# A change to a kernel

A Trainium2 kernel in raw Bass. Each change is traced through the code before it is run; then its result is given, and at the end why.

## The inputs

From the reference program:

~~~python
kernel_name = 'mk_dlrm_tower_d1_rec_r8_0ed058'
~~~

The reference program's inputs, by name, type and shape:

~~~text
dense_ctx: float32 [1024, 16]
ids: int32 [1024, 40]
tbl_0: float32 [12500, 16]
tbl_1: float32 [1000, 16]
tbl_2: float32 [1250, 16]
tbl_3: float32 [1000, 16]
tbl_4: float32 [12500, 16]
tbl_5: float32 [12500, 16]
tbl_6: float32 [12500, 16]
tbl_7: float32 [1000, 16]
tbl_8: float32 [1000, 16]
tbl_9: float32 [12500, 16]
tbl_10: float32 [1250, 16]
tbl_11: float32 [1250, 16]
tbl_12: float32 [1000, 16]
tbl_13: float32 [1000, 16]
tbl_14: float32 [1000, 16]
tbl_15: float32 [125000, 16]
tbl_16: float32 [125000, 16]
tbl_17: float32 [1000, 16]
tbl_18: float32 [1250, 16]
tbl_19: float32 [1000, 16]
tbl_20: float32 [1000, 16]
tbl_21: float32 [125000, 16]
tbl_22: float32 [125000, 16]
tbl_23: float32 [1250, 16]
tbl_24: float32 [12500, 16]
tbl_25: float32 [1000, 16]
tbl_26: float32 [1000, 16]
tbl_27: float32 [12500, 16]
tbl_28: float32 [12500, 16]
tbl_29: float32 [1250, 16]
tbl_30: float32 [1250, 16]
tbl_31: float32 [12500, 16]
tbl_32: float32 [1250, 16]
tbl_33: float32 [12500, 16]
tbl_34: float32 [125000, 16]
tbl_35: float32 [1250, 16]
tbl_36: float32 [12500, 16]
tbl_37: float32 [125000, 16]
tbl_38: float32 [125000, 16]
tbl_39: float32 [125000, 16]
W_top1: float32 [400, 512]
b_top1: float32 [512]
W_top2: float32 [512, 256]
b_top2: float32 [256]
W_top3: float32 [256, 1]
L0_rec_k0: float32 [128, 40, 40]
L0_rec_k1: float32 [128, 128, 40]
L0_rec_k2: float32 [128, 128, 40]
~~~

## The kernel

This version passes the check below. Parts that the changes do not touch are left out, as marked.

~~~python
from contextlib import ExitStack
import numpy as np
import concourse.bass as bass
from concourse import mybir
B, M, D, H = 1024, 40, 16, 128
TILE_B, GROUP_B, CHUNK_B = 128, 32, 8
TILES = B // TILE_B
GROUPS = TILE_B // GROUP_B
CHUNKS = GROUP_B // CHUNK_B
TILE_CHUNKS = GROUPS * CHUNKS
NG = GROUP_B * D
NC = CHUNK_B * D
# ... lines 13 to 20 stand in the diff
PR = REP * M
BLOCKS = (M // 2 + 1) // REP
GM = M + 1
TABLES = M
# ... lines 25 to 31 stand in the diff
    f32, f32r, i32 = mybir.dt.float32, mybir.dt.float32r, mybir.dt.int32
    ALU, ACT, AX = mybir.AluOpType, mybir.ActivationFunctionType, mybir.AxisListType
    ctx = ExitStack()
    with ctx:
        def sb(name, shape, dt=f32):
            return ctx.enter_context(nc.sbuf_tensor(name, shape, dt))
        def sem(name):
            return ctx.enter_context(nc.semaphore(name))
# ... lines 40 to 46 stand in the diff
        w0L = sb("w0L", [PR, BLOCKS, H], f32r)
        k1H = sb("k1H", [H, M * H], f32r)
        k1L = sb("k1L", [H, M * H], f32r)
        k2 = sb("k2", [H, M, H])
        w1 = sb("w1", [H, 3, 512])
        w1d = sb("w1d", [D, 512])
        b1 = sb("b1", [128, 4])
        w2 = sb("w2", [128, 4, 256])
        b2 = sb("b2", [128, 2])
# ... lines 56 to 63 stand in the diff
        prodL = sb("prodL", [PR, 2, NG], f32r)
        xH = sb("xH", [H, NG], f32r)
        xL = sb("xL", [H, NG], f32r)
# ... lines 67 to 88 stand in the diff
        rows_used = sem("rows_used")
        sel_ready = sem("sel_ready")
        w0_sum = sem("w0_sum")
        w0_high = sem("w0_high")
        k_ready = sem("k_ready")
        prep_ps = sem("prep_ps")
        prep_high = sem("prep_high")
        prep_low = sem("prep_low")
        eT_ready = sem("eT_ready")
        rep_ps = sem("rep_ps")
        rep_ready = sem("rep_ready")
        shift_ps = sem("shift_ps")
        prod_ready = sem("prod_ready")
        prodH_ready = sem("prodH_ready")
        prodL_ready = sem("prodL_ready")
# ... lines 104 to 133 stand in the diff
                    if at == s:
                        what()
                bank_work(s)
            for at, what in others:
                if at >= GSTEPS:
                    what()
        def all_tiles(eng, tile):
            tile(0, True, False)
            with eng.Fori(1, TILES - 1) as t:
                tile(t, False, False)
            tile(TILES - 1, False, True)
        @block.sync
        def _(sp):
            sp.dma_start(idx[:, :], ids[0:TILE_B, :]).then_inc(idx_in, 16)
            sp.dma_start(ident[:, :], ident_in).then_inc(consts_in, 16)
            sp.dma_start(sel_raw[:, :], sel_in).then_inc(consts_in, 16)
            sp.dma_start(mask[:, :], mask_in).then_inc(consts_in, 16)
            sp.dma_start(w0a, k0a_in).then_inc(w0_in, 16)
            sp.dma_start(w0b, k0b_in).then_inc(w0_in, 16)
            sp.dma_start(k1raw, k1_in).then_inc(k1_loaded, 16)
            sp.dma_start(k2[:, :, :], k2_in).then_inc(tail_in, 16)
            sp.dma_start(w1[:, :, :], w1_in).then_inc(tail_in, 16)
            sp.dma_start(w1d[:, :], w1d_in).then_inc(tail_in, 16)
            sp.dma_start(b1[:, :], b1_in).then_inc(tail_in, 16)
            sp.dma_start(w2[:, :, :], w2_in).then_inc(tail_in, 16)
# ... lines 159 to 167 stand in the diff
        @block.gpsimd
        def _(pool):
            pool.sem_inc(add_done, CREDIT_ADD)
            def gather(f):
                pool.indirect_dma_start(rows[:, f, :], None, tables[f],
                                        bass.IndirectOffsetOnAxis(idx[:, f:f + 1], 0)
                                        ).then_inc(gathered, 16)
# ... lines 175 to 231 stand in the diff
            dve.sem_inc(x2_ready, CREDIT_ONE)
            dve.memset(eHL[:, :, :].bitcast(f32), 0.0).then_inc(sel_ready, 1)
            dve.wait_ge(consts_in, 48)
            dve.tensor_copy(sel[:, :], sel_raw[:, :]).then_inc(sel_ready, 1)
            dve.wait_ge(w0_in, 32)
            dve.tensor_tensor(w0a, w0a, w0b, ALU.add).then_inc(w0_sum, 1)
            dve.wait_ge(w0_high, 1)
            dve.tensor_tensor(w0L[:, :, :].rearrange("p j h -> p (j h)"), w0a,
                              w0H[:, :, :].rearrange("p j h -> p (j h)").bitcast(f32),
                              ALU.subtract).then_inc(k_ready, 1)
            dve.wait_ge(w0_high, 2)
            dve.tensor_tensor(k1L[:, :], k1raw, k1H[:, :].bitcast(f32),
# ... lines 244 to 250 stand in the diff
            def product(S, j):
                dve.wait_ge(shift_ps, BLOCKS * S + j + 1)
                if j == 0:
                    dve.wait_ge(rep_ready, S + 1)
# ... lines 255 to 261 stand in the diff
                dve.wait_ge(prod_used, BLOCKS * S + max(j - 1, 0))
                dve.tensor_tensor(prodL[:, j % 2, :], prod[:, j % 2, :],
                                  prodH[:, j % 2, :].bitcast(f32),
                                  ALU.subtract).then_inc(prodL_ready, 1)
            def x_low(S, part_):
                lo, hi = ((0, 3 * NC), (3 * NC, NG))[part_]
                dve.wait_ge(xH_ready, 2 * S + part_ + 1)
                if part_:
                    dve.tensor_reduce(z1[:, bass.ds(S * GROUP_B, GROUP_B)],
                                      pX1[:, :].rearrange("h (b d) -> h b d", d=D),
                                      AX.X, ALU.add)
# ... lines 273 to 297 stand in the diff
                            dve.tensor_scalar(acc, y_q, scalar, None,
                                              ALU.mult).then_inc(stt_done, 1)
                        else:
                            dve.wait_ge(stt_done, STTS * C + u - 1 + CREDIT_STT)
                            dve.scalar_tensor_tensor(acc, y_q, scalar, acc, ALU.mult,
                                                     ALU.add).then_inc(stt_done, 1)
# ... lines 304 to 325 stand in the diff
                if j < BLOCKS:
                    product(0, j)
                if j:
                    product_l(0, j - 1)
# ... lines 330 to 335 stand in the diff
            act.preload_act_table(ACT.Relu)
            act.wait_ge(w0_sum, 1)
            act.activation(w0H[:, :, :].rearrange("p j h -> p (j h)"), w0a,
                           ACT.Copy).then_inc(w0_high, 1)
            act.wait_ge(k1_loaded, 16)
            act.activation(k1H[:, :], k1raw, ACT.Copy).then_inc(w0_high, 1)
            def prep_h(T, r):
# ... lines 343 to 358 stand in the diff
                act.activation(prodH[:, j % 2, :], prod[:, j % 2, :],
                               ACT.Copy).then_inc(prodH_ready, 1)
            def x_high(S, part_):
                lo, hi = ((0, 3 * NC), (3 * NC, NG))[part_]
                act.wait_ge(prod_used, BLOCKS * (S + 1))
                act.activation(xH[:, lo:hi], pX1[:, lo:hi], ACT.Copy).then_inc(xH_ready, 1)
            def copy_G(C, T, ch):
                act.wait_ge(g_ps, C + 1 + CREDIT_ONE)
                dst = G[:, bass.ds(T % 2, 1), :, ch * CHUNK_B:(ch + 1) * CHUNK_B]
                act.activation(dst.rearrange("h one m b -> h (one b) m"),
                               pG[:, 0:CHUNK_B * GM].rearrange("h (b m) -> h b m", m=GM),
                               ACT.Copy).then_inc(g_copied, 1)
            def copy_z2(T):
# ... lines 372 to 424 stand in the diff
            prep_eT(0, 1)
            rep(0)
            for j in range(BLOCKS):
# ... lines 428 to 436 stand in the diff
            for half in range(2):
                for o in range(4):
                    n += 1
                    act.wait_ge(mlp_ps, n)
                    act.activation(h1[:, o, :], banks[(n - 1) % 4][:, :], ACT.Relu,
                                   bias=b1[:, o:o + 1]).then_inc(mlp_act, 1)
                for o in range(2):
                    n += 1
                    act.wait_ge(mlp_ps, n)
                    act.activation(h2[:, o, :], banks[(n - 1) % 4][:, :], ACT.Relu,
                                   bias=b2[:, o:o + 1]).then_inc(mlp_act, 1)
                n += 1
                act.wait_ge(mlp_ps, n)
                act.activation(y[:, half * 512:(half + 1) * 512], banks[(n - 1) % 4][0:1, :],
                               ACT.Copy).then_inc(mlp_act, 1)
        @block.tensor
# ... lines 453 to 467 stand in the diff
                                      ident[:, :], start=True, stop=True)
                    a.then_inc(prep_ps, 1)
                    if r == 3:
                        pe.wait_ge(prep_ps, 6 * T + 4)
                        pe.sem_inc(rows_used, 1)
                else:
                    for q in range(TILE_CHUNKS // 2):
                        c = (r - 4) * (TILE_CHUNKS // 2) + q
                        a = pe.matmul(ps[:, q * M:(q + 1) * M],
                                      eHL[:, c * CHUNK_B:(c + 1) * CHUNK_B, :].rearrange(
                                          "k b d -> k (b d)"),
                                      sel[:, 8 * PR:8 * PR + M], start=True, stop=True)
                    a.then_inc(prep_ps, 1)
            def e_group(g):
                return eHL[:, g * GROUP_B:(g + 1) * GROUP_B, :].rearrange("k b d -> k (b d)")
            def replicate(S, g, prepT):
# ... lines 484 to 498 stand in the diff
                if j == 0:
                    pe.wait_ge(xL_ready, 2 * S)
                pe.matmul(pX1[:, :], w0H[:, j, :], prodH[:, j % 2, :], start=j == 0, stop=False)
# ... lines 502 to 565 stand in the diff
                    pe.wait_ge(sel_ready, 2)
                prep(0, r)
# ... lines 568 to 586 stand in the diff
                done = 7 * half
                for o in range(4):
                    oc = slice(o * 128, (o + 1) * 128)
                    ps = Y[n % 4]
                    if n >= 4:
                        pe.wait_ge(mlp_act, n - 3)
                    pe.matmul(ps[:, :], w1[:, 0, oc], z1[:, b], start=True, stop=False)
                    pe.matmul(ps[:, :], w1[:, 1, oc], z2[:, b], start=False, stop=False)
                    pe.matmul(ps[:, :], w1[:, 2, oc], z3[:, b], start=False, stop=False)
                    pe.matmul(ps[:, :], w1d[:, oc], dense[:, b], start=False,
                              stop=True).then_inc(mlp_ps, 1)
                    n += 1
                for o in range(2):
                    pe.wait_ge(mlp_act, done + 4)
                    for k in range(4):
                        a = pe.matmul(Y[n % 4][:, :], w2[:, k, o * 128:(o + 1) * 128],
# ... lines 603 to 606 left out
                for k in range(2):
                    a = pe.matmul(Y[n % 4][0:1, :], w3[:, k:k + 1], h2[:, k, :],
# ... lines 609 to 611 left out
def _constants():
    sel = np.zeros((EK, 8 * PR + M), np.float32)
    for q in range(8):
        for r in range(REP):
            shift = 0 if q == 0 else REP * (q - 1) + r
            for a in range(M):
                for base in (0, LO):
                    sel[base + (a + shift) % M, q * PR + r * M + a] = 1.0
    for m in range(M):
        sel[m, 8 * PR + m] = sel[LO + m, 8 * PR + m] = 1.0
    mask = (np.arange(128)[:, None] // D == np.arange(CHUNK_B)[None, :]).astype(np.float32)
    return np.eye(128, dtype=np.float32), sel, mask
def kernel(**inputs):
    import concourse.bacc as bacc
    from concourse.bass_utils import run_bass_kernel_spmd
    x = {k: np.asarray(v) for k, v in inputs.items()}
    ident, sel, mask = _constants()
    k0 = x["L0_rec_k0"]
    a = np.arange(M)
    k0a = np.zeros((BLOCKS, REP, M, H), np.float32)
    k0b = np.zeros((BLOCKS, REP, M, H), np.float32)
    for s in range(BLOCKS * REP):
# ... lines 634 to 636 left out
    def by_row(k):
        return np.ascontiguousarray(k.transpose(1, 2, 0, 3).reshape(PR, BLOCKS * H))
    arrays = {
        "ids": x["ids"],
        **{f"tbl_{f}": x[f"tbl_{f}"] for f in range(TABLES)},
        "ident": ident, "sel": sel, "mask": mask,
        "k0a": by_row(k0a), "k0b": by_row(k0b),
        "k1": x["L0_rec_k1"].transpose(1, 2, 0).reshape(H, M * H),
        "k2": x["L0_rec_k2"].transpose(1, 2, 0),
        "w1": x["W_top1"][0:3 * H].reshape(3, H, 512).transpose(1, 0, 2),
        "w1d": x["W_top1"][3 * H:],
# ... lines 648 to 653 left out
    arrays = {f"in_{k}": np.ascontiguousarray(v) for k, v in arrays.items()}
# ... lines 655 to 658 left out
    names = ("ident", "sel", "mask", "k0a", "k0b", "k1", "k2", "w1", "w1d", "b1", "w2", "b2",
             "w3", "dense")
    build(nc, aps["in_ids"], [aps[f"in_tbl_{f}"] for f in range(TABLES)],
# ... lines 662 to 664 left out
~~~

## The check

Each version is built for the chip and then run in the instruction-level simulator with its race detector on. The run must end, and the outputs must be finite and agree with the reference within bounds. A version can fail by a data race, a semaphore race, a deadlock, NaN or inf, wrong values, a read of memory that it has not written, or a refusal by the build. The simulator fills memory that was never written with NaN and refuses most reads of bytes that still belong to an earlier tile.

## Change 1, to the kernel above

~~~diff
--- before.py
+++ after.py
@@ -13,8 +13,12 @@
 BANK_M = 512 // H
 STEPS = M // BANK_M
 GSTEPS = STEPS * CHUNKS
-HALF = STEPS // 2
-STTS = HALF * BANK_M
+DVE_STEPS = (0, 3, 5, 8)
+ACT_STEPS = (1, 2, 4, 6, 7, 9)
+NDVE, NACT = len(DVE_STEPS), len(ACT_STEPS)
+STTS = NDVE * BANK_M
+ADDS = NACT - 1
+RING = 4
 LO = 64
 EK = LO + M
 REP = 3
@@ -25,7 +29,7 @@
 PARTIALS = BANK_M + 2
 CREDIT_STT = 2 * BANK_M
 CREDIT_ACT = 2
-CREDIT_ADD = 4
+CREDIT_ADD = 3
 CREDIT_ONE = 1
 def build(nc, ids, tables, ident_in, sel_in, mask_in, k0a_in, k0b_in, k1_in, k2_in, w1_in, w1d_in,
           b1_in, w2_in, b2_in, w3_in, dense_in, out):
@@ -40,7 +44,6 @@
         idx = sb("idx", [TILE_B, M], i32)
         rows = sb("rows", [TILE_B, M, D])
         ident = sb("ident", [128, 128])
-        sel_raw = sb("sel_raw", [EK, 8 * PR + M])
         sel = sb("sel", [EK, 8 * PR + M], f32r)
         mask = sb("mask", [128, CHUNK_B])
         w0H = sb("w0H", [PR, BLOCKS, H], f32r)
@@ -56,8 +59,8 @@
         w3 = sb("w3", [128, 2])
         dense = sb("dense", [D, B])
         eHL = sb("eHL", [EK, TILE_B, D], f32r)
-        eT = sb("eT", [128, 2 * TILE_CHUNKS * M])
-        eTc = sb("eTc", [128, 2, M])
+        eT = sb("eT", [128, TILE_CHUNKS, M])
+        eTg = sb("eTg", [128, 2, CHUNKS, M])
         eRep = sb("eRep", [PR, NG])
         prod = sb("prod", [PR, 2, NG])
         prodH = sb("prodH", [PR, 2, NG], f32r)
@@ -67,22 +70,26 @@
         scaled = sb("scaled", [128, 4, BANK_M * H])
         part = sb("part", [128, 2, PARTIALS, H])
         x2 = sb("x2", [128, 2, H])
-        eBlk = sb("eBlk", [128, 2, CHUNK_B, GM])
+        eBlk = sb("eBlk", [128, 2, CHUNKS, CHUNK_B, GM])
         G = sb("G", [H, 2, GM, TILE_B])
         z1 = sb("z1", [H, B])
         z2 = sb("z2", [H, B])
         z3 = sb("z3", [H, B])
+        z3p = sb("z3p", [H, 3, TILE_B])
         y = sb("y", [1, B])
         Gflat = G[:, :, :, :].rearrange("p a m b -> p (a m b)")
         k1raw = Gflat[:, 0:M * H]
         w0a = Gflat[0:PR, M * H:M * H + BLOCKS * H]
         w0b = Gflat[0:PR, M * H + BLOCKS * H:M * H + 2 * BLOCKS * H]
+        sel_raw = Gflat[0:EK, M * H + 2 * BLOCKS * H:M * H + 2 * BLOCKS * H + 8 * PR + M]
         h1 = scaled
-        h2 = sb("h2", [128, 2, 512])
+        h2 = part[:, :, :, :].rearrange("p s a h -> p (s a h)")[:, 0:2 * 512].rearrange(
+            "p (c n) -> p c n", c=2)
         def bank(name):
             return ctx.enter_context(nc.psum_tensor(name, [128, 512], f32))
-        Y = [bank(f"Y{i}") for i in range(4)]
-        pSel, pZ, pX1, pG = bank("pSel"), bank("pZ"), bank("pX1"), bank("pG")
+        Y = [bank(f"Y{i}") for i in range(RING)]
+        pSel = [bank("pSel0"), bank("pSel1")]
+        pX1, pG = bank("pX1"), bank("pG")
         idx_in, consts_in, w0_in, k1_loaded, tail_in = map(
             sem, ("idx_in", "consts_in", "w0_in", "k1_loaded", "tail_in"))
         gathered = sem("gathered")
@@ -104,30 +111,41 @@
         prod_used = sem("prod_used")
         xH_ready = sem("xH_ready")
         xL_ready = sem("xL_ready")
-        y_even = sem("y_even")
-        y_odd = sem("y_odd")
+        y_dve = sem("y_dve")
+        y_act = sem("y_act")
         stt_done = sem("stt_done")
         act_done = sem("act_done")
         add_done = sem("add_done")
         x2_ready = sem("x2_ready")
-        eTc_ready = sem("eTc_ready")
-        eBlk_ready = sem("eBlk_ready")
+        eTg_in = [sem("eTg_in0"), sem("eTg_in1")]
+        eBlk_in = [sem("eBlk_in0"), sem("eBlk_in1")]
         g_ps = sem("g_ps")
         g_copied = sem("g_copied")
         z3_ps = sem("z3_ps")
-        z_copied = sem("z_copied")
-        mask_set = sem("mask_set")
+        z3_copied = sem("z3_copied")
+        z3_ready = sem("z3_ready")
+        z2_ready = sem("z2_ready")
+        blk_clear = sem("blk_clear")
         mlp_ps = sem("mlp_ps")
         mlp_act = sem("mlp_act")
         stored = sem("stored")
         block = ctx.enter_context(nc.Block())
         def sel_m(q):
             return sel[:, q * PR:(q + 1) * PR]
-        def eT_at(T, ch):
-            return (T % 2) * (TILE_CHUNKS * M) + ch * M
-        def layer1_times(prep):
-            rep, first, gap = (13, 15, 3) if prep else (2, 4, 4)
-            return rep, [first + gap * j for j in range(BLOCKS)]
+        SHIFT_AT = [2 + 7 * j // 2 for j in range(BLOCKS)]
+        PRODUCT, HIGH, LOW, ADD = 3, 5, 6, 10
+        PREP_AT = (25, 26, 30, 31, 36, 37)
+        Z3_AT = ((0, 22), (0, 32), (1, 2))
+        Z3_M = (0, 13, 26, M)
+        def wait_bank_free(pe, S, s):
+            c, i = divmod(s - RING, STEPS)
+            C = S * CHUNKS + c
+            if i in DVE_STEPS:
+                pe.wait_ge(stt_done, BANK_M * (NDVE * C + DVE_STEPS.index(i) + 1) + CREDIT_STT)
+            else:
+                pe.wait_ge(act_done, NACT * C + ACT_STEPS.index(i) + 1 + CREDIT_ACT)
+        def group_count(T, g):
+            return T * (GROUPS // 2) + g // 2 + 1
         def in_steps(bank_work, others):
             for s in range(GSTEPS):
                 for at, what in others:
@@ -159,9 +177,35 @@
             sp.dma_start(b2[:, :], b2_in).then_inc(tail_in, 16)
             sp.dma_start(w3[:, :], w3_in).then_inc(tail_in, 16)
             sp.dma_start(dense[:, :], dense_in).then_inc(tail_in, 16)
-            with sp.Fori(1, TILES) as t:
-                sp.wait_ge(rows_used, t)
-                sp.dma_start(idx[:, :], ids[bass.ds(t * TILE_B, TILE_B), :]).then_inc(idx_in, 16)
+            def next_indices(T):
+                sp.wait_ge(rows_used, T)
+                sp.dma_start(idx[:, :], ids[bass.ds(T * TILE_B, TILE_B), :]).then_inc(idx_in, 16)
+            def scalars_of(T, g):
+                S = T * GROUPS + g
+                if g == 0:
+                    sp.wait_ge(eT_ready, 2 * (T + 1))
+                if not (isinstance(T, int) and S < 2):
+                    sp.wait_ge(stt_done, STTS * CHUNKS * (S - 1) + CREDIT_STT)
+                    sp.wait_ge(act_done, NACT * CHUNKS * (S - 1) + CREDIT_ACT)
+                    sp.wait_ge(g_ps, CHUNKS * (S - 1) + CREDIT_ONE)
+                src = eT[:, g * CHUNKS:(g + 1) * CHUNKS, :]
+                sp.dma_start(eTg[:, g % 2, :, :], src).then_inc(eTg_in[g % 2], 16)
+                for b in range(CHUNK_B):
+                    n = slice(b * D, (b + 1) * D)
+                    sp.dma_start(eBlk[n, g % 2, :, b, 0:M],
+                                 eT[n, g * CHUNKS:(g + 1) * CHUNKS, :]).then_inc(eBlk_in[g % 2], 16)
+            next_indices(1)
+            sp.wait_ge(blk_clear, 3)
+            for g in range(GROUPS):
+                scalars_of(0, g)
+            next_indices(2)
+            with sp.Fori(1, TILES - 2) as T:
+                for g in range(GROUPS):
+                    scalars_of(T, g)
+                next_indices(T + 2)
+            with sp.Fori(TILES - 2, TILES) as T:
+                for g in range(GROUPS):
+                    scalars_of(T, g)
             sp.wait_ge(mlp_act, 14)
             sp.dma_start(out.rearrange("b one -> one b"), y[:, :]).then_inc(stored, 16)
             sp.wait_ge(stored, 16)
@@ -175,57 +219,51 @@
             pool.wait_ge(idx_in, 16)
             for f in range(TABLES):
                 gather(f)
+            pool.memset(eBlk[:, :, :, :, :], 0.0).then_inc(blk_clear, 1)
+            pool.wait_ge(blk_clear, 1)
             pool.wait_ge(consts_in, 48)
             for slot in range(2):
-                pool.tensor_copy(eBlk[:, slot, :, M], mask[:, :]).then_inc(mask_set, 1)
-            def scalars_of(C, T, ch, slot):
-                pool.wait_ge(eT_ready, 2 * T + 2)
-                pool.wait_ge(stt_done, STTS * (C - 1) + CREDIT_STT)
-                pool.wait_ge(act_done, HALF * (C - 1) + CREDIT_ACT)
-                at = eT_at(T, ch)
-                pool.tensor_copy(eTc[:, slot, :], eT[:, bass.ds(at, M)]).then_inc(eTc_ready, 1)
-                pool.wait_ge(eTc_ready, C + 1)
-                pool.wait_ge(g_ps, C)
-                pool.tensor_tensor(
-                    eBlk[:, slot, :, 0:M], mask[:, :, None].to_broadcast([128, CHUNK_B, M]),
-                    eTc[:, slot, None, :].to_broadcast([128, CHUNK_B, M]),
-                    ALU.mult).then_inc(eBlk_ready, 1)
-            def first_scalars():
-                pool.wait_ge(eT_ready, 2)
-                pool.tensor_copy(eTc[:, 0, :], eT[:, 0:M]).then_inc(eTc_ready, 1)
-                pool.tensor_tensor(
-                    eBlk[:, 0, :, 0:M], mask[:, :, None].to_broadcast([128, CHUNK_B, M]),
-                    eT[:, None, 0:M].to_broadcast([128, CHUNK_B, M]), ALU.mult
-                ).then_inc(eBlk_ready, 1)
-            def tile(T, first, last):
-                fields = list(range(TABLES))
+                pool.tensor_copy(eBlk[:, slot, :, :, M],
+                                 mask[:, None, :].to_broadcast([128, CHUNKS, CHUNK_B])
+                                 ).then_inc(blk_clear, 1)
+            early, late = TILE_CHUNKS - CHUNKS, 10
+            ahead = [3] * CHUNKS
+            behind = [3] * 8 + [2] * 2
+            assert sum(ahead) + sum(behind) == TABLES
+            fields = {}
+            f = 0
+            for ch, n in [*zip(range(early, TILE_CHUNKS), ahead), *zip(range(late), behind)]:
+                fields[ch] = list(range(f, f + n))
+                f += n
+            def tile(T, gather_next, gather_after):
                 for ch in range(TILE_CHUNKS):
                     C = T * TILE_CHUNKS + ch
-                    slot = ch % 2
-                    acc = part[:, slot, 0:BANK_M, :].rearrange("p a h -> p (a h)")
-                    if ch == 0 and not last:
-                        pool.wait_ge(idx_in, 16 * (T + 2))
-                    for i in range(1, HALF):
-                        k = ch * HALF + i
-                        pool.wait_ge(act_done, HALF * C + i + 1 + CREDIT_ACT)
+                    acc = part[:, ch % 2, 0:BANK_M, :].rearrange("p a h -> p (a h)")
+                    due = list(fields.get(ch, ())) if (gather_after if ch >= early
+                                                       else gather_next) else []
+                    if ch == early and due:
+                        pool.wait_ge(idx_in, 16 * (T + 3))
+                    for i in range(1, NACT):
+                        k = ch * NACT + i
+                        pool.wait_ge(act_done, NACT * C + i + 1 + CREDIT_ACT)
                         if i == 1:
                             pool.wait_ge(x2_ready, C)
                             a, b_ = scaled[:, (k - 1) % 4, :], scaled[:, k % 4, :]
                         else:
-                            pool.wait_ge(add_done, 4 * C + (i - 1) + CREDIT_ADD)
+                            pool.wait_ge(add_done, ADDS * C + (i - 1) + CREDIT_ADD)
                             a, b_ = acc, scaled[:, k % 4, :]
                         pool.tensor_tensor(acc, a, b_, ALU.add).then_inc(add_done, 1)
-                        if i == 2 and not (last and ch == TILE_CHUNKS - 1):
-                            nxt = ch + 1
-                            if nxt < TILE_CHUNKS:
-                                scalars_of(C + 1, T, nxt, 1 - slot)
-                            else:
-                                scalars_of(C + 1, T + 1, 0, 1 - slot)
-                        if not last and fields and (i != 2 or ch < CHUNKS):
-                            gather(fields.pop(0))
-                assert last or not fields
-            first_scalars()
-            all_tiles(pool, tile)
+                        if due and i in (1, 3, 5):
+                            gather(due.pop(0))
+            pool.wait_ge(idx_in, 32)
+            for ch in range(early, TILE_CHUNKS):
+                for f in fields[ch]:
+                    gather(f)
+            tile(0, True, True)
+            with pool.Fori(1, TILES - 2) as T:
+                tile(T, True, True)
+            tile(TILES - 2, True, False)
+            tile(TILES - 1, False, False)
         @block.vector
         def _(dve):
             dve.sem_inc(stt_done, CREDIT_STT)
@@ -244,7 +282,7 @@
                               ALU.subtract).then_inc(k_ready, 1)
             def prep_l(T, r):
                 dve.wait_ge(prep_high, 4 * T + r + 1)
-                src = (pSel if r % 2 == 0 else pZ)[0:M, :].rearrange("m (d b) -> m b d", d=4)
+                src = pSel[r % 2][0:M, :].rearrange("m (d b) -> m b d", d=4)
                 dve.tensor_tensor(eHL[LO:EK, :, 4 * r:4 * r + 4], src,
                                   eHL[0:M, :, 4 * r:4 * r + 4].bitcast(f32),
                                   ALU.subtract).then_inc(prep_low, 1)
@@ -255,7 +293,7 @@
                 used = BLOCKS * S + max(j - 1, 0)
                 dve.wait_ge(prodH_ready, used)
                 dve.wait_ge(prodL_ready, used)
-                dve.tensor_tensor(prod[:, j % 2, :], pSel[0:PR, :], eRep[:, :],
+                dve.tensor_tensor(prod[:, j % 2, :], pSel[(j + 1) % 2][0:PR, :], eRep[:, :],
                                   ALU.mult).then_inc(prod_ready, 1)
             def product_l(S, j):
                 dve.wait_ge(prodH_ready, BLOCKS * S + j + 1)
@@ -273,25 +311,32 @@
                 dve.tensor_tensor(xL[:, lo:hi], pX1[:, lo:hi], xH[:, lo:hi].bitcast(f32),
                                   ALU.subtract).then_inc(xL_ready, 1)
             def sum_x2(C, slot):
-                dve.wait_ge(add_done, 4 * C + 4 + CREDIT_ADD)
+                dve.wait_ge(add_done, ADDS * (C + 1) + CREDIT_ADD)
                 dve.wait_ge(stt_done, STTS * (C + 1) + CREDIT_STT)
                 dve.wait_ge(g_ps, C)
                 dve.tensor_reduce(x2[:, slot, :], part[:, slot, :, :].rearrange("p a h -> p h a"),
                                   AX.X, ALU.add).then_inc(x2_ready, 1)
-            def group(T, g, nxt, prep, first):
+            def sum_z3(T):
+                dve.wait_ge(z3_copied, 3 * (T + 1))
+                dve.tensor_reduce(z3[:, bass.ds(T * TILE_B, TILE_B)],
+                                  z3p[:, :, :].rearrange("h a b -> h b a"), AX.X,
+                                  ALU.add).then_inc(z3_ready, 1)
+            def group(T, g, nxt, prep, first, zero):
                 S = T * GROUPS + g
                 def bank_work(s):
-                    if s % 2:
+                    c, i = divmod(s, STEPS)
+                    if i not in DVE_STEPS:
                         return
-                    c, i = divmod(s, STEPS)
                     C = S * CHUNKS + c
-                    if i == 0:
-                        dve.wait_ge(eTc_ready, C + 1)
+                    k = DVE_STEPS.index(i)
+                    if s == 0:
+                        dve.wait_ge(eTg_in[g % 2], 16 * group_count(T, g))
+                    if k == 0:
                         dve.wait_ge(x2_ready, C)
-                    dve.wait_ge(y_even, S * (GSTEPS // 2) + s // 2 + 1)
+                    dve.wait_ge(y_dve, NDVE * C + k + 1)
                     for q in range(BANK_M):
-                        u = (i // 2) * BANK_M + q
-                        scalar = eTc[:, c % 2, i * BANK_M + q:i * BANK_M + q + 1]
+                        u = k * BANK_M + q
+                        scalar = eTg[:, g % 2, c, i * BANK_M + q:i * BANK_M + q + 1]
                         y_q = Y[s % 4][:, q * H:(q + 1) * H]
                         acc = part[:, c % 2, BANK_M + u % 2, :]
                         if u < 2:
@@ -304,22 +349,23 @@
                 others = [(3, lambda: x_low(S, 1))]
                 for c in range(CHUNKS):
                     if not (first and c == 0):
-                        others.append((c * STEPS + 7, lambda c=c: sum_x2(
+                        others.append((c * STEPS + 6, lambda c=c: sum_x2(
                             S * CHUNKS + c - 1, (c + 1) % 2)))
                 if prep:
-                    for r, at in enumerate((3, 4, 7, 8)):
-                        others.append((at, lambda r=r: prep_l(T + 1, r)))
+                    for r in range(4):
+                        others.append((PREP_AT[r] + 3, lambda r=r: prep_l(T + 1, r)))
+                if g == 1 and not zero:
+                    others.append((10, lambda: sum_z3(T - 1)))
                 if nxt:
-                    _, times = layer1_times(prep)
-                    for j, at in enumerate(times):
-                        others.append((at + 1, lambda j=j: product(S + 1, j)))
-                        others.append((at + 3, lambda j=j: product_l(S + 1, j)))
-                    others.append((max(times[-1] + 7, 37), lambda: x_low(S + 1, 0)))
+                    for j, at in enumerate(SHIFT_AT):
+                        others.append((at + PRODUCT, lambda j=j: product(S + 1, j)))
+                        others.append((at + LOW, lambda j=j: product_l(S + 1, j)))
+                    others.append((35, lambda: x_low(S + 1, 0)))
                 in_steps(bank_work, others)
             def tile(T, first, last):
                 for g in range(GROUPS):
                     end = g == GROUPS - 1
-                    group(T, g, not (last and end), end and not last, first and g == 0)
+                    group(T, g, not (last and end), g == 2 and not last, first and g == 0, first)
             for r in range(4):
                 prep_l(0, r)
             for j in range(BLOCKS + 1):
@@ -330,6 +376,7 @@
             x_low(0, 0)
             all_tiles(dve, tile)
             sum_x2(TILES * TILE_CHUNKS - 1, 1)
+            sum_z3(TILES - 1)
         @block.scalar
         def _(act):
             act.sem_inc(act_done, CREDIT_ACT)
@@ -343,16 +390,20 @@
                 act.wait_ge(prep_ps, 6 * T + r + 1)
                 if isinstance(T, int) and T == 0:
                     act.wait_ge(sel_ready, 1)
-                src = (pSel if r % 2 == 0 else pZ)[0:M, :].rearrange("m (d b) -> m b d", d=4)
+                src = pSel[r % 2][0:M, :].rearrange("m (d b) -> m b d", d=4)
                 act.activation(eHL[0:M, :, 4 * r:4 * r + 4], src, ACT.Copy).then_inc(prep_high, 1)
             def prep_eT(T, r):
                 act.wait_ge(prep_ps, 6 * T + 4 + r + 1)
-                n = TILE_CHUNKS * M // 2
-                act.activation(eT[:, bass.ds(eT_at(T, 0) + r * n, n)],
-                               (pSel if r == 0 else pZ)[:, 0:n], ACT.Copy).then_inc(eT_ready, 1)
+                if r == 0 and not (isinstance(T, int) and T == 0):
+                    act.wait_ge(eTg_in[1], 16 * (GROUPS // 2) * T)
+                    act.wait_ge(eBlk_in[0], 16 * CHUNK_B * (GROUPS // 2) * T)
+                    act.wait_ge(eBlk_in[1], 16 * CHUNK_B * (GROUPS // 2) * T)
+                half = TILE_CHUNKS // 2
+                act.activation(eT[:, r * half:(r + 1) * half, :].rearrange("n c m -> n (c m)"),
+                               pSel[r][:, 0:half * M], ACT.Copy).then_inc(eT_ready, 1)
             def rep(S):
                 act.wait_ge(rep_ps, S + 1)
-                act.activation(eRep[:, :], pSel[0:PR, :], ACT.Copy).then_inc(rep_ready, 1)
+                act.activation(eRep[:, :], pSel[0][0:PR, :], ACT.Copy).then_inc(rep_ready, 1)
             def product_h(S, j):
                 act.wait_ge(prod_ready, BLOCKS * S + j + 1)
                 act.wait_ge(prod_used, BLOCKS * S + max(j - 1, 0))
@@ -372,53 +423,55 @@
                 act.wait_ge(g_copied, TILE_CHUNKS * (T + 1))
                 act.activation(z2[:, bass.ds(T * TILE_B, TILE_B)],
                                G[:, bass.ds(T % 2, 1), M, :].rearrange("h one b -> h (one b)"),
-                               ACT.Copy)
-            def copy_z3(T):
-                act.wait_ge(z3_ps, T + 1)
-                act.activation(z3[:, bass.ds(T * TILE_B, TILE_B)], pZ[:, 0:TILE_B],
-                               ACT.Copy).then_inc(z_copied, 1)
-            def group(T, g, nxt, prep, first):
+                               ACT.Copy).then_inc(z2_ready, 1)
+            def copy_z3(T, w):
+                act.wait_ge(z3_ps, 3 * T + w + 1)
+                if w == 0 and not (isinstance(T, int) and T == 0):
+                    act.wait_ge(z3_ready, T)
+                act.activation(z3p[:, w, :], pG[:, 0:TILE_B], ACT.Copy).then_inc(z3_copied, 1)
+            def group(T, g, nxt, prep, first, zero):
                 S = T * GROUPS + g
                 def bank_work(s):
-                    if s % 2 == 0:
+                    c, i = divmod(s, STEPS)
+                    if i not in ACT_STEPS:
                         return
-                    c, i = divmod(s, STEPS)
                     C = S * CHUNKS + c
-                    k = s // 2
-                    if i == 1:
-                        act.wait_ge(eTc_ready, C + 1)
-                    act.wait_ge(add_done, 4 * C + i // 2 + 1)
-                    act.wait_ge(y_odd, S * (GSTEPS // 2) + k + 1)
+                    k = ACT_STEPS.index(i)
+                    if s == ACT_STEPS[0]:
+                        act.wait_ge(eTg_in[g % 2], 16 * group_count(T, g))
+                    act.wait_ge(add_done, ADDS * C + min(k, 4))
+                    act.wait_ge(y_act, NACT * C + k + 1)
                     for q in range(BANK_M):
-                        a = act.activation(scaled[:, k % 4, q * H:(q + 1) * H],
-                                           Y[s % 4][:, q * H:(q + 1) * H], ACT.Copy,
-                                           scale=eTc[:, c % 2, i * BANK_M + q:i * BANK_M + q + 1])
+                        a = act.activation(scaled[:, (c * NACT + k) % 4, q * H:(q + 1) * H],
+                                           Y[s % RING][:, q * H:(q + 1) * H], ACT.Copy,
+                                           scale=eTg[:, g % 2, c, i * BANK_M + q:i * BANK_M + q + 1])
                     a.then_inc(act_done, 1)
                 others = [(2, lambda: x_high(S, 1))]
                 for c in range(CHUNKS):
-                    if not (first and c == 0):
-                        ch = g * CHUNKS + c - 1
-                        others.append((c * STEPS + 10, lambda c=c, ch=ch: copy_G(
-                            S * CHUNKS + c - 1, T if ch >= 0 else T - 1, ch % TILE_CHUNKS)))
-                if g == 0 and not first:
-                    others.append((12, lambda: copy_z2(T - 1)))
-                    others.append((34, lambda: copy_z3(T - 1)))
+                    ch = g * CHUNKS + c - 2
+                    if not (first and c < 2):
+                        others.append((c * STEPS + 2, lambda c=c, ch=ch: copy_G(
+                            S * CHUNKS + c - 2, T if ch >= 0 else T - 1, ch % TILE_CHUNKS)))
+                if g == 0 and not zero:
+                    others.append((14, lambda: copy_z2(T - 1)))
+                for w, (zg, at) in enumerate(Z3_AT):
+                    if g == zg and not zero:
+                        others.append((at + 6, lambda w=w: copy_z3(T - 1, w)))
                 if prep:
-                    for r, at in enumerate((2, 3, 6, 7)):
-                        others.append((at, lambda r=r: prep_h(T + 1, r)))
-                    others.append((12, lambda: prep_eT(T + 1, 0)))
-                    others.append((13, lambda: prep_eT(T + 1, 1)))
+                    for r in range(4):
+                        others.append((PREP_AT[r] + 2, lambda r=r: prep_h(T + 1, r)))
+                    for r in range(2):
+                        others.append((PREP_AT[4 + r] + 1, lambda r=r: prep_eT(T + 1, r)))
                 if nxt:
-                    at_rep, times = layer1_times(prep)
-                    others.append((at_rep + 1, lambda: rep(S + 1)))
-                    for j, at in enumerate(times):
-                        others.append((at + 2, lambda j=j: product_h(S + 1, j)))
-                    others.append((max(times[-1] + 6, 36), lambda: x_high(S + 1, 0)))
+                    others.append((1, lambda: rep(S + 1)))
+                    for j, at in enumerate(SHIFT_AT):
+                        others.append((at + HIGH, lambda j=j: product_h(S + 1, j)))
+                    others.append((34, lambda: x_high(S + 1, 0)))
                 in_steps(bank_work, others)
             def tile(T, first, last):
                 for g in range(GROUPS):
                     end = g == GROUPS - 1
-                    group(T, g, not (last and end), end and not last, first and g == 0)
+                    group(T, g, not (last and end), g == 2 and not last, first and g == 0, first)
             for r in range(4):
                 prep_h(0, r)
             prep_eT(0, 0)
@@ -428,9 +481,11 @@
                 product_h(0, j)
             x_high(0, 0)
             all_tiles(act, tile)
-            copy_G(TILES * TILE_CHUNKS - 1, TILES - 1, TILE_CHUNKS - 1)
+            for ch in range(TILE_CHUNKS - 2, TILE_CHUNKS):
+                copy_G((TILES - 1) * TILE_CHUNKS + ch, TILES - 1, ch)
             copy_z2(TILES - 1)
-            copy_z3(TILES - 1)
+            for w in range(3):
+                copy_z3(TILES - 1, w)
             act.wait_ge(tail_in, 128)
             n = 0
             banks = [Y[0], Y[1], Y[2], Y[3]]
@@ -453,15 +508,13 @@
         def _(pe):
             pe.sem_inc(g_ps, CREDIT_ONE)
             def prep(T, r):
-                ps = pSel if r % 2 == 0 else pZ
-                if r == 0:
-                    pe.wait_ge(gathered, 16 * TABLES * (T + 1))
+                ps = pSel[r % 2]
+                if r < 2:
+                    if r == 0:
+                        pe.wait_ge(gathered, 16 * TABLES * (T + 1))
                     pe.wait_ge(prod_ready, BLOCKS * GROUPS * T)
-                elif r == 1:
-                    if not (isinstance(T, int) and T == 0):
-                        pe.wait_ge(z_copied, T - 1)
                 else:
-                    pe.wait_ge(prep_low, 4 * T + min(r, 5) - 1 + (r == 4))
+                    pe.wait_ge(prep_low, 4 * T + min(r - 1, 4) + (r == 4))
                 if r < 4:
                     for q in range(4):
                         a = pe.matmul(ps[0:M, q * TILE_B:(q + 1) * TILE_B], rows[:, :, 4 * r + q],
@@ -484,15 +537,19 @@
                 if prepT is not None:
                     pe.wait_ge(eT_ready, 2 * prepT + 1)
                 else:
+                    pe.wait_ge(prod_ready, BLOCKS * S - 1)
+                pe.matmul(pSel[0][0:PR, :], sel_m(0), e_group(g), start=True,
+                          stop=True).then_inc(rep_ps, 1)
+            def shift(S, g, j, prepT):
+                if j == 0 and prepT is not None:
+                    pe.wait_ge(eT_ready, 2 * prepT + 2)
+                elif j == 0:
                     pe.wait_ge(prod_ready, BLOCKS * S)
-                pe.matmul(pSel[0:PR, :], sel_m(0), e_group(g), start=True,
-                          stop=True).then_inc(rep_ps, 1)
-            def shift(S, g, j):
-                if j == 0:
+                elif j == 1:
                     pe.wait_ge(rep_ready, S + 1)
                 else:
-                    pe.wait_ge(prod_ready, BLOCKS * S + j)
-                pe.matmul(pSel[0:PR, :], sel_m(1 + j), e_group(g), start=True,
+                    pe.wait_ge(prod_ready, BLOCKS * S + j - 1)
+                pe.matmul(pSel[(j + 1) % 2][0:PR, :], sel_m(1 + j), e_group(g), start=True,
                           stop=True).then_inc(shift_ps, 1)
             def add_block(S, j):
                 pe.wait_ge(prodL_ready, BLOCKS * S + j + 1)
@@ -502,64 +559,72 @@
                 pe.matmul(pX1[:, :], w0L[:, j, :], prodH[:, j % 2, :], start=False, stop=False)
                 pe.matmul(pX1[:, :], w0H[:, j, :], prodL[:, j % 2, :], start=False,
                           stop=j == BLOCKS - 1).then_inc(prod_used, 1)
-            def make_G(C, slot):
+            def make_G(C, T, ch):
+                g, c = divmod(ch, CHUNKS)
+                slot = ch % 2
                 pe.wait_ge(x2_ready, C + 1 + CREDIT_ONE)
-                pe.wait_ge(eBlk_ready, C + 1)
+                if c == 0:
+                    pe.wait_ge(eBlk_in[g % 2], 16 * CHUNK_B * group_count(T, g))
                 pe.wait_ge(g_copied, C)
+                for w, (zg, at) in enumerate(Z3_AT):
+                    if (g * GSTEPS + (c + 2) * STEPS + 1 - 11 < zg * GSTEPS + at
+                            <= g * GSTEPS + (c + 2) * STEPS + 1):
+                        if not (isinstance(T, int) and T == 0):
+                            pe.wait_ge(z3_copied, 3 * (T - 1) + w + 1)
                 pe.matmul(pG[:, 0:CHUNK_B * GM], x2[:, slot, :],
-                          eBlk[:, slot, :, :].rearrange("n b m -> n (b m)"), start=True,
+                          eBlk[:, g % 2, c, :, :].rearrange("n b m -> n (b m)"), start=True,
                           stop=True).then_inc(g_ps, 1)
-            def z3_part(T, m0, m1):
-                if m0 == 0:
+            def z3_part(T, w, m0, m1):
+                if m0 == Z3_M[0]:
                     pe.wait_ge(g_copied, TILE_CHUNKS * (T + 1))
                 for m in range(m0, m1):
-                    a = pe.matmul(pZ[:, 0:TILE_B], k2[:, m, :],
+                    a = pe.matmul(pG[:, 0:TILE_B], k2[:, m, :],
                                   G[:, bass.ds(T % 2, 1), m, :].rearrange("h one b -> h (one b)"),
-                                  start=m == 0, stop=m == M - 1)
-                if m1 == M:
+                                  start=m == Z3_M[w], stop=m == Z3_M[w + 1] - 1)
+                if m1 == Z3_M[w + 1]:
                     a.then_inc(z3_ps, 1)
-            def group(T, g, nxt, prep_next, first):
+            def group(T, g, nxt, prep_next, first, zero):
                 S = T * GROUPS + g
                 def bank_work(s):
                     c, i = divmod(s, STEPS)
-                    k = S * (GSTEPS // 2) + s // 2
                     if s == 0:
                         pe.wait_ge(xL_ready, 2 * S + 1)
                     if s == 3 * STEPS:
                         pe.wait_ge(xL_ready, 2 * S + 2)
-                    if s % 2 == 0:
-                        pe.wait_ge(stt_done, BANK_M * (k + 1) + BANK_M)
-                    else:
-                        pe.wait_ge(act_done, k + 1)
+                    if not (first and s < RING):
+                        wait_bank_free(pe, S, s)
                     x, w = slice(c * NC, (c + 1) * NC), slice(i * 512, (i + 1) * 512)
-                    pe.matmul(Y[s % 4][:, :], xH[:, x], k1H[:, w], start=True, stop=False)
-                    pe.matmul(Y[s % 4][:, :], xH[:, x], k1L[:, w], start=False, stop=False)
-                    pe.matmul(Y[s % 4][:, :], xL[:, x], k1H[:, w], start=False,
-                              stop=True).then_inc(y_odd if s % 2 else y_even, 1)
+                    pe.matmul(Y[s % RING][:, :], xH[:, x], k1H[:, w], start=True, stop=False)
+                    pe.matmul(Y[s % RING][:, :], xH[:, x], k1L[:, w], start=False, stop=False)
+                    pe.matmul(Y[s % RING][:, :], xL[:, x], k1H[:, w], start=False,
+                              stop=True).then_inc(y_dve if i in DVE_STEPS else y_act, 1)
                 others = []
                 for c in range(CHUNKS):
-                    if not (first and c == 0):
-                        others.append((c * STEPS + 9, lambda c=c: make_G(
-                            S * CHUNKS + c - 1, (c + 1) % 2)))
-                if g == 0 and not first:
-                    for q in range(M // 2):
-                        others.append((12 + q, lambda q=q: z3_part(T - 1, 2 * q, 2 * q + 2)))
+                    ch = g * CHUNKS + c - 2
+                    if not (first and c < 2):
+                        others.append((c * STEPS + 1, lambda c=c, ch=ch: make_G(
+                            S * CHUNKS + c - 2, T if ch >= 0 else T - 1, ch % TILE_CHUNKS)))
+                for w, (zg, at) in enumerate(Z3_AT):
+                    if g == zg and not zero:
+                        ms = np.linspace(Z3_M[w], Z3_M[w + 1], 7).astype(int).tolist()
+                        for q in range(6):
+                            others.append((at + q, lambda w=w, a=ms[q], b=ms[q + 1]: z3_part(
+                                T - 1, w, a, b)))
                 if prep_next:
-                    for r, at in enumerate((0, 1, 4, 5, 10, 11)):
+                    for r, at in enumerate(PREP_AT):
                         others.append((at, lambda r=r: prep(T + 1, r)))
                 if nxt:
-                    at_rep, times = layer1_times(prep_next)
                     gn = (g + 1) % GROUPS
-                    others.append((at_rep, lambda: replicate(
-                        S + 1, gn, T + 1 if prep_next else None)))
-                    for j, at in enumerate(times):
-                        others.append((at, lambda j=j: shift(S + 1, gn, j)))
-                        others.append((at + 5, lambda j=j: add_block(S + 1, j)))
+                    prepared = T + 1 if gn == 0 else None
+                    others.append((0, lambda: replicate(S + 1, gn, prepared)))
+                    for j, at in enumerate(SHIFT_AT):
+                        others.append((at, lambda j=j: shift(S + 1, gn, j, prepared)))
+                        others.append((at + ADD, lambda j=j: add_block(S + 1, j)))
                 in_steps(bank_work, others)
             def tile(T, first, last):
                 for g in range(GROUPS):
                     end = g == GROUPS - 1
-                    group(T, g, not (last and end), end and not last, first and g == 0)
+                    group(T, g, not (last and end), g == 2 and not last, first and g == 0, first)
             pe.wait_ge(consts_in, 48)
             for r in range(6):
                 if r == 4:
@@ -568,19 +633,24 @@
             replicate(0, 0, 0)
             for j in range(BLOCKS + 1):
                 if j < BLOCKS:
-                    shift(0, 0, j)
+                    shift(0, 0, j, 0)
                 if j == 1:
                     pe.wait_ge(k_ready, 1)
                 if j:
                     add_block(0, j - 1)
             pe.wait_ge(k_ready, 2)
             all_tiles(pe, tile)
-            make_G(TILES * TILE_CHUNKS - 1, 1)
+            for ch in range(TILE_CHUNKS - 2, TILE_CHUNKS):
+                make_G((TILES - 1) * TILE_CHUNKS + ch, TILES - 1, ch)
+            for w in range(3):
+                if w:
+                    pe.wait_ge(z3_copied, 3 * (TILES - 1) + w)
+                z3_part(TILES - 1, w, Z3_M[w], Z3_M[w + 1])
             pe.wait_ge(tail_in, 128)
-            z3_part(TILES - 1, 0, M)
-            pe.wait_ge(z_copied, TILES)
+            pe.wait_ge(z3_ready, TILES)
+            pe.wait_ge(z2_ready, TILES)
             pe.wait_ge(stt_done, STTS * TILES * TILE_CHUNKS + CREDIT_STT)
-            pe.wait_ge(act_done, HALF * TILES * TILE_CHUNKS + CREDIT_ACT)
+            pe.wait_ge(act_done, NACT * TILES * TILE_CHUNKS + CREDIT_ACT)
             n = 0
             for half in range(2):
                 b = slice(half * 512, (half + 1) * 512)
~~~

### Trace

1. The diff, in order.
 - Constants: ten steps per chunk split as DVE_STEPS (4) and ACT_STEPS (6). STTS=16, ADDS=5, RING=4, CREDIT_ADD=3.
 - SBUF: sel_raw moves into Gflat and h2 into part. eT is single; eTg, z3p and a larger eBlk are added.
 - PSUM: pZ goes, pSel becomes two banks, and z3 moves into pG.
 - Semaphores: y_dve/y_act, eTg_in[2], eBlk_in[2], z3_copied, z3_ready, z2_ready, blk_clear.
 - SP: scalar DMAs per group, and index loads two tiles ahead.
 - Pool: eBlk clear and mask, five adds per chunk, gathers split 12 ahead and 28 behind.
 - DVE/ACT: new step lists, sum_z3, copy_z3 in three parts, copy_G two chunks late.
 - PE: new prep/replicate/shift waits, make_G two chunks late, z3_part in three windows, a new tail.

2. Space and aliases. PSUM is 4+2+1+1 = 8 banks. SBUF bytes per partition: eBlk +7872, eT -2560, eTg +960, sel_raw -4000, z3p +1536, h2 -4096, so it shrinks. Gflat has 2·41·128 = 10496 floats, and sel_raw ends at 5120+1792+1000 = 7912. It lies in G slot 1, first written for tile 1, long after `sel_ready` reached 2. h2 needs 1024 of part's 1536 floats. Its writes follow the last make_G, which waited for the last sum_x2. All fit.

3. Does the scaled ring get overwritten early? ACT waits `ADDS * C + min(k, 4)`, with credit 3. Item k=0 replaces item 2 of C-1, whose add 2 gives 5(C-1)+2+3 = 5C. k=3 replaces item 5: 5(C-1)+5+3 = 5C+3. k=4 replaces item 0, consumed by add 1: 5C+4. k=5 replaces item 1, also add 1. Every value matches. Group offset 24 is 0 mod 4, so Pool's `ch * NACT + i` names the same slots.

4. Y ring. s=4 frees step 0: stt_done 4·(0+1)+8. s=0 of a later group gives divmod(-4,10) = (-1,6), thus C=4S-1 and ACT index 3, wait 6C+4+2. Correct at the edge. The consumers' `NDVE * C + k + 1` and `NACT * C + k + 1` agree with PE's increments.

5. Indices and gathers. 3·4+3·8+2·2 = 40 fields. Tile 1's first 12 follow `idx_in` 32, issued after rows_used 1. Tile T at ch 12 waits 16(T+3), loaded after rows_used T+2, raised by prep(T+1,3) in g=2 step 31. The last gathers for T+1 are in ch 9, before prep at step 25 of g=2 (ch 10). No cycle. SP loads 1, 2, then 3..7. Tile 6 gathers no tile beyond 7.

6. Scalar DMAs. Slot g%2 for group S waits for stt_done, act_done and g_ps of all chunks below 4(S-1), so every reader of S-2 is done. These readers also waited for the earlier DMAs, so no increments of two groups mix: each wait is for the full count, 16 or 128 per group. `prep_eT` overwrites eT after odd eTg loads and both eBlk counts. The even eTg loads are covered by ACT's own group-2 wait. blk_clear 3 orders memset and mask before SP's writes.

7. Two pSel banks. `replicate` waits `BLOCKS * S - 1`: product 5 read pSel[0]. shift 0 waits 7S before using pSel[1]; shift 1 waits for rep_ready; shift j≥2 waits 7S+j-1, product j-2. Could rep overwrite eRep while product 6 reads it? ACT's preceding product_h(…,6) waited for that product's prod_ready, so it is ordered. prep r<2 waits 28T, r=2..5 waits prep_low +1,+2,+4,+4, which is enough.

8. x2. sum_x2(C-1) at step 6 waits g_ps C-1, meaning make_G(C-3) is done, the last user of that slot. make_G(C-2) at step 1 waits x2_ready C. ACT's copy_G at step 2 waits for g_ps. These counts hold.

9. pG is now shared. In group g=0 of tile T≥1, make_G runs at steps 1, 11, 21, 31 with ch = c-2: 14, 15 of T-1, then 0 and 1 of T. So step 21 writes pG for C=16T. z3 windows start at g0 step 22, g0 step 32, g1 step 2, each just after a make_G. Does z3_part wait until ACT has copied that G?

10. The only wait is `if m0 == Z3_M[0]: pe.wait_ge(g_copied, TILE_CHUNKS * (T + 1))`. Called with T-1, it asks for 16T. That count is reached by copying ch 15 of T-1, at ACT step 12. Copying C=16T would make 16T+1. For T=1: make_G(16) itself waited g_copied 16, so the wait at step 22 for 16 adds nothing. Then `pe.matmul(pG[:, 0:TILE_B], k2[:, 0, :], …, start=True)` overwrites pG.

11. Can something else between them order it? PE between make_G and z3_part has only bank_work(21), which waits act_done for step 17 (index 4 of chunk 1). ACT's copy_G(16) is at its step 22, later. At step 22 z3_part stands in `others` ahead of shift and add_block, so their waits come after. Nothing orders ACT's read of `pG[:, 0:CHUNK_B * GM]` (328 columns) before PE's write of columns 0:128. PE's matmuls stay in order among themselves but not against ACT. The Trainium skill's PSUM page says ScalarE and TensorE on one bank and quadrant at once collide, with no arbitration.

12. The second window: m0=13 is not 0, so no wait at all after make_G(16T+1) at step 31. The third, g1 step 2 after make_G(16T+2), is the same. The opposite direction is guarded: make_G waits `z3_copied` for w=0 at step 31 and likewise later, and copy_z3 waits z3_ps. In the tail, the g_copied and z3_copied waits do cover all parts.

13. Weighing. Rings, gathers, scalar DMAs and aliases close by count. The fault met first is in tile 1, group 0: PE writes pG while ACT may still be reading chunk 16 out of it, with no ordering on any schedule. G could also get z3 data, but the unordered access should be reported first. Forecast: a data race on pG.

Verdict before the run: it fails with a data race (chance of passing: 4 in 100).

### Result

The version deadlocked.

~~~text
DeadlockException: Deadlock detected!
simulate(): machine quiescent with 47 timeline(s) still parked — deadlock:
  core 0 I-114: parked on SemWait { wait: SyncWait { sync_type: semaphore, id: 106, ant_name: Some("rows_used"), wait_mode: sem_ge_imm, wait_value: Some(2), wait_reg: None }, receive_overhead_ns: 0 }
  core 0 I-2843: parked on SemWait { wait: SyncWait { sync_type: semaphore, id: 124, ant_name: Some("y_dve"), wait_mode: sem_ge_imm, wait_value: Some(43), wait_reg: None }, receive_overhead_ns: 11 }
  core 0 I-6261: parked on SemWait { wait: SyncWait { sync_type: semaphore, id: 125, ant_name: Some("y_act"), wait_mode: sem_ge_imm, wait_value: Some(64), wait_reg: None }, receive_overhead_ns: 8 }
  core 0 I-767: parked on SemWait { wait: SyncWait { sync_type: semaphore, id: 127, ant_name: Some("act_done"), wait_mode: sem_ge_imm, wait_value: Some(66), wait_reg: None }, receive_overhead_ns: 8 }
  core 0 I-9331: parked on SemWait { wait: SyncWait { sync_type: semaphore, id: 118, ant_name: Some("prod_ready"), wait_mode: sem_ge_imm, wait_value: Some(28), wait_reg: None }, receive_overhead_ns: 29 }
[cut]
~~~

## Trying a fix

PE is parked on `prod_ready` 28, which is `BLOCKS * GROUPS * T` in `prep(1, 0)`, run at step 25 of tile 0's group 2. Count 28 is `product(3, 6)`, placed at DVE step 23 + 3 = 26, behind DVE's `bank_work(25)`. That bank work waits `y_dve` 4*10 + 2 + 1 = 43, but PE runs `prep` before its own bank 25. `PREP_AT` and the unchanged count close this cycle. `prep(1, 0)` writes `pSel[0]`, last read by product 5, so 27 suffices; `pSel[1]` needs 28, reachable at step 26. Lowering the count keeps the schedule. Trace steps 9 to 12 also hold: tile 1 would race on `pG`. Each z3 window must wait for its preceding chunk's copy, 16T+1, +2 and +3 in tile T; the tail needs only 16*TILES.

~~~diff
--- before.py
+++ after.py
@@ -513,5 +513,6 @@
                     if r == 0:
                         pe.wait_ge(gathered, 16 * TABLES * (T + 1))
-                    pe.wait_ge(prod_ready, BLOCKS * GROUPS * T)
+                    if not (isinstance(T, int) and T == 0):
+                        pe.wait_ge(prod_ready, BLOCKS * GROUPS * T - 1 + r)
                 else:
                     pe.wait_ge(prep_low, 4 * T + min(r - 1, 4) + (r == 4))
@@ -576,6 +577,7 @@
                           stop=True).then_inc(g_ps, 1)
             def z3_part(T, w, m0, m1):
-                if m0 == Z3_M[0]:
-                    pe.wait_ge(g_copied, TILE_CHUNKS * (T + 1))
+                if m0 == Z3_M[w]:
+                    newer = 0 if isinstance(T, int) and T == TILES - 1 else w + 1
+                    pe.wait_ge(g_copied, TILE_CHUNKS * (T + 1) + newer)
                 for m in range(m0, m1):
                     a = pe.matmul(pG[:, 0:TILE_B], k2[:, m, :],
~~~

Product 5 sits at DVE step 22, so 27 arrives before PE's step 25; PE then issues bank 25, which lets product 6 raise 28 for step 26. The z3 waits ask for copies at ACT steps 22, 32 and 2, which need only banks PE has already issued. The tail adds no newer chunk, so its count is reached. The remaining risk is a fault in later tiles, which the deadlock kept from running. Chance of passing: 80 in 100.

The patched version passed the check.

The run confirms that the patched version ends with right values and no race report, though it was not run on a chip. It does not show the `pG` race itself, or either hunk alone. By the code the patch cures both faults. It keeps the schedule and gives up the overlap of `z3_part` with the copy. Each z3 wait names the newest copy; in the tail the waits for w=1 and w=2 are redundant. A later `PREP_AT` is another place to mend.

## Why change 1 failed

A wait must be reachable from work that precedes it. Each engine's stream runs in order, and `in_steps` runs a step's `others` before `bank_work(s)`. Before the change, `prep` ran in group 3, after every product of group 2's steps. z3 wrote `pZ`, a bank it shared with `prep` and not with `make_G`; in the shared `pG` it needs a wait for the last reader, ACT's copy of G. A chip would hang too; the Trainium skill's hang page names unsatisfiable semaphore waits as a cause. The chip case was not run.

The trace in hindsight. Step 7 went wrong. It noted "prep r<2 waits 28T" and called the waits enough, which tests only whether `pSel` is safe to reuse. Laying `at + PRODUCT` for j=6 beside `PREP_AT[0]`, with DVE's step 25 in `DVE_STEPS`, would have shown the cycle. Step 5's "No cycle" covered index loads and gathers, yet relied on that same `prep` completing.

Steps 9 to 12 named a different fault, and by the code it is real. The failing run stopped in tile 0 and could not show it, and the patched version orders those accesses. Step 13's ranking is false, since tile 0, group 2 comes before tile 1.

To carry over. When work for the next tile moves to an earlier step of a hand-made schedule, check for each wait it makes that the awaited increment's engine can reach it using only work that the waiting engine has already issued, bank steps or other, as well as that the count protects the buffer.
